# A change to a kernel

A Trainium2 kernel in Tile. Each change is traced through the code before it is run; then its result is given, and at the end why.

## The kernel

This version passes the check below.

~~~python
import math
from contextlib import ExitStack
import concourse.bass as bass
import concourse.tile as tile
from concourse import mybir
from concourse.bass import ds
from concourse.masks import make_identity
from concourse._compat import with_exitstack
F32 = mybir.dt.float32
I32 = mybir.dt.int32
AF = mybir.ActivationFunctionType
ALU = mybir.AluOpType
AX = mybir.AxisListType
PSUM = bass.MemoryType.PSUM
DRAM = bass.MemoryType.DRAM
P = 128
D = 128
GT = 8
GE = GT * P
W = 128
WG = 512
GL = 4
NB = 4
HB = 6
OB = 3
EG = 2
XB = 4
FB = 4
EP = 51
EPS = 1e-5
def batches_of(n_nodes):
    batches = []
    n0 = 0
    while n0 < n_nodes:
        nt = min(NB, (n_nodes - n0) // P)
        rows = P if nt else n_nodes - n0
        nt = max(nt, 1)
        batches.append((n0, rows, nt))
        n0 += rows * nt
    return batches
def last_groups(n_nodes, n_edges):
    ng = -(-n_edges // GE)
    groups = []
    for end in range(NB * P, n_nodes + NB * P, NB * P):
        share = min(end / n_nodes, 1.0)
        edges = share * n_edges + 5 * math.sqrt(n_edges * share * (1 - share)) + 16
        groups.append(min(ng - 1, -(-math.ceil(edges) // GE) - 1))
    return groups
def starts_needed(n_nodes, n_edges):
    ng = -(-n_edges // GE)
    need = [0] * ng
    for b, e in enumerate(last_groups(n_nodes, n_edges)):
        for g in range(e + 1, ng):
            need[g] = min((b + 1) * NB * P, n_nodes)
    return need
@with_exitstack
def kernel_body(
    ctx: ExitStack,
    tc: tile.TileContext,
    n_edges: int,
    x: bass.AP,
    src_t: bass.AP,
    dst_t: bass.AP,
    ef_t: bass.AP,
    need: bass.AP,
    w_rel_t: bass.AP,
    w_root_t: bass.AP,
    b_rel: bass.AP,
    we1: bass.AP,
    be1: bass.AP,
    we2: bass.AP,
    be2: bass.AP,
    wn1: bass.AP,
    bn1: bass.AP,
    wn2: bass.AP,
    bn2: bass.AP,
    out: bass.AP,
):
    nc = tc.nc
    N = x.shape[0]
    EF = we1.shape[0]
    assert EF <= EP == ef_t.shape[0]
    NT = src_t.shape[1]
    NG = NT // GT
    NW = -(-N // WG)
    assert NG <= 512 and N + W <= NW * WG
    ready = last_groups(N, n_edges)
    NBT = len(ready)
    batches = [(b * NB * P, min(NB, -(-(N - b * NB * P) // P))) for b in range(NBT)]
    FG = min(NG, NBT + FB)
    def rows_of(ap, n0, rows, nt):
        return ap[n0 : n0 + rows * nt, :].rearrange("(t p) d -> p t d", p=rows)
    def all_rows(t, rows, nt):
        return t.unsqueeze(1).to_broadcast([P, NB, D])[:rows, :nt, :]
    const = ctx.enter_context(tc.tile_pool(name="const", bufs=1))
    dram = ctx.enter_context(tc.tile_pool(name="dram", bufs=1, space=DRAM))
    def single(shape, name, dtype=F32):
        return const.tile(shape, dtype, name=name)
    h0_d = dram.tile([N, D], F32, name="h0_d")
    h1_d = dram.tile([N, D], F32, name="h1_d")
    agg = single([P, NW * WG], "agg")
    keep = single([P, -(-N // P), D], "keep")
    src_sb = single([P, NT], "src_sb", I32)
    rel = single([P, NG, GT], "rel")
    base_i = single([1, NG], "base_i", I32)
    bad_i = single([1, 1], "bad_i", I32)
    w_root_sb, w_rel_sb = single([D, D], "w_root_sb"), single([D, D], "w_rel_sb")
    we1_sb, we2_sb = single([EF, D], "we1_sb"), single([D, D], "we2_sb")
    wn1_sb, wn2_sb = single([D, D], "wn1_sb"), single([D, D], "wn2_sb")
    be1_sb, bn1_sb = single([D, 1], "be1_sb"), single([D, 1], "bn1_sb")
    be2_sb = single([P, D], "be2_sb")
    b_rel_r, bn2_r = single([1, NB, D], "b_rel_r"), single([1, NB, D], "bn2_r")
    ident, iota = single([P, P], "ident"), single([P, WG], "iota")
    eps, ones_c, ones_r = single([P, 1], "eps"), single([P, 1], "ones_c"), single([1, P], "ones_r")
    zero = single([P, 1], "zero")
    with (
        tc.tile_pool(name="fast", bufs=1) as fp,
        tc.tile_pool(name="fast_ps", bufs=1, space=PSUM) as pp,
    ):
        def many(n, shape, name, dtype=F32):
            return [fp.tile(shape, dtype, name=f"{name}{i}") for i in range(n)]
        base_f, need_f, count = (many(1, [1, NG], n)[0] for n in ("base_f", "need_f", "count"))
        inside_n, = many(1, [P, 1], "inside_n")
        total, = many(1, [1, 2], "total")
        hs = many(HB, [P, GT, D], "hs")
        oh = many(OB, [P, GT, W], "oh")
        ef = many(2, [P, EG * GE], "ef")
        dst_i = ef[1][:, :NT].bitcast(I32).rearrange("p (g t) -> p g t", t=GT)
        hid = many(2, [P, GT * P], "hid")
        st, mv = many(2, [P, NB, 6], "st"), many(2, [P, NB, 2], "mv")
        sd, rs, nm = many(2, [P, NB], "sd"), many(2, [P, NB], "rs"), many(2, [P, NB], "nm")
        stn, mvn = many(3, [P, NB, 6], "stn"), many(3, [P, NB, 2], "mvn")
        sdn, rsn, nmn = (many(3, [P, NB], n) for n in ("sdn", "rsn", "nmn"))
        xt = many(XB, [P, NB, D], "xt")
        hT = many(1, [P, NB, P], "hT")
        h0 = many(3, [P, NB, D], "h0")
        h1 = h0[:2]
        hid2 = many(1, [P, NB * P], "hid2")
        ot = xt[:3]
        assert NT <= EG * GE
        io_b, ap0, ap1, b3 = (pp.tile([P, WG], F32, name=f"bank{i}") for i in range(4))
        hp_b, wp_b = (pp.tile([P, 2 * WG], F32, name=f"pair{i}") for i in range(2))
        io, ap = io_b[:, :W], [ap0[:, :W], ap1[:, :W]]
        op = b3.rearrange("p (t d) -> p t d", d=D)
        wp = wp_b.rearrange("p (t d) -> p t d", d=D)
        tp = wp_b[:, :WG].rearrange("p (t d) -> p t d", d=P)
        rp = wp_b[:, WG:].rearrange("p (t d) -> p t d", d=D)
        b4 = hp_b[:, :WG]
        AB = len(ap)
        V, A, T, G, S = nc.vector, nc.scalar, nc.tensor, nc.gpsimd, nc.sync
        sems, counts, seen, done = {}, {}, {}, {}
        def inc(ins, sem, by=1):
            if sem not in sems:
                sems[sem], counts[sem] = tc.alloc_semaphore(f"s_{sem}"), 0
            ins.then_inc(sems[sem], by)
            counts[sem] += by
            return sem, counts[sem]
        def at(engine, *needs):
            best = {}
            for need_ in needs:
                if need_ is not None:
                    best[need_[0]] = max(best.get(need_[0], 0), need_[1])
            for sem, n in best.items():
                if n > seen.get((engine.engine, sem), 0):
                    seen[engine.engine, sem] = n
                    engine.wait_ge(sems[sem], n)
        tiles_of = [min(GT, -(-(n_edges - g * GE) // P)) for g in range(NG)]
        def fetch(layer, g):
            k = layer * NG + g
            at(G, done["src", 0 if g < 8 else 1], done.get(("ap", k - HB)))
            if layer:
                at(G, *(done["h1 out", b] for b in range(max(0, NBT - 2), NBT)))
            elif g >= FG:
                at(G, *(done["h0 out", b] for b in range(max(0, NBT - 3), NBT)))
            for t in range(tiles_of[g]):
                ins = G.indirect_dma_start(
                    out=hs[k % HB][:, t, :], out_offset=None,
                    in_=h1_d if layer else x if g < FG else h0_d,
                    in_offset=bass.IndirectOffsetOnAxis(
                        ap=src_sb[:, g * GT + t : g * GT + t + 1], axis=0
                    ),
                )
                done["hs", k] = inc(ins, f"hs{k % HB}", 16)
        def compare(layer, g):
            n = tiles_of[g]
            k = layer * NG + g
            at(V, done.get(("ap", k - OB)), done["rel"])
            return V.tensor_tensor(
                oh[k % OB][:, :n, :],
                io.unsqueeze(1).to_broadcast([P, n, W]),
                rel[:, g, :n].unsqueeze(2).to_broadcast([P, n, W]),
                ALU.is_equal,
            )
        def stats(xr, n, rows, st_, mv_, sd_, free):
            at(V, *free)
            for t in range(n):
                ins = V.bn_stats(st_[:rows, t, :], xr[:rows, t, :])
            at(V, inc(ins, "dve"))
            for t in range(n):
                ins = V.bn_aggr(mv_[:rows, t, :], st_[:rows, t, :])
            at(A, inc(ins, "dve"))
            ins = A.activation(sd_[:rows, :n], mv_[:rows, :n, 1], AF.Sqrt, bias=eps[:rows])
            return inc(ins, "act")
        def scales(n, rows, mv_, sd_, rs_, nm_, deviations):
            at(V, deviations)
            ins = V.reciprocal(rs_[:rows, :n], sd_[:rows, :n])
            at(V, inc(ins, "dve"))
            ins = V.scalar_tensor_tensor(
                nm_[:rows, :n], mv_[:rows, :n, 0], -1.0, rs_[:rows, :n], op0=ALU.mult, op1=ALU.mult
            )
            return inc(ins, "dve")
        def normalized(h, xr, n, rows, rs_, nm_):
            for t in range(n):
                ins = A.activation(
                    h[:rows, t, :], xr[:rows, t, :], AF.Relu,
                    bias=nm_[:rows, t : t + 1], scale=rs_[:rows, t : t + 1],
                )
            return inc(ins, "act")
        pending, later, clock = [], [], [0]
        def push(unit):
            clock[0] += 1
            unit[0]()
            while pending:
                pending.pop()()
            pending.append(unit[1])
            while later and later[0][0] <= clock[0]:
                later.pop(0)[1]()
        def norm(g, c):
            n = min(NB, tiles_of[g] - c * NB)
            xr = hs[g % HB][:, c * NB : (c + 1) * NB, :]
            dev = []
            def first():
                dev.append(stats(xr, n, P, st[c], mv[c], sd[c], (done["hs", g], done.get(("h", c)))))
            def second():
                at(A, scales(n, P, mv[c], sd[c], rs[c], nm[c], *dev))
                done["h", c] = done["h of", g] = normalized(xr, xr, n, P, rs[c], nm[c])
            return first, second
        def load(g):
            n = min(EG, NG - g)
            e = ef[g // EG % 2]
            at(S, done.get(("hp", g - EG - 1)), done["inside"])
            ins = S.dma_start(out=e[:EP, : n * GE], in_=ef_t[:, g * GE : (g + n) * GE])
            done["ef", g // EG] = inc(ins, f"ef{g // EG % 2}", 16)
        def hidden(g):
            n = tiles_of[g] * P
            at(T, done["ef", g // EG], done.get(("hid", g - 1)), done["const"])
            e = ef[g // EG % 2][:EF, g % EG * GE : (g % EG + 1) * GE]
            for c in range(0, n, WG):
                m = min(WG, n - c)
                ins = T.matmul(hp_b[:, c : c + m], we1_sb, e[:, c : c + m], start=True, stop=True)
            done["hp", g] = inc(ins, "pe")
            at(A, done["hp", g], done.get(("wp", g - 2)))
            ins = A.activation(hid[g % 2][:, :n], hp_b[:, :n], AF.Silu, bias=be1_sb)
            done["hid", g] = inc(ins, "act")
        def weigh(g):
            n = tiles_of[g]
            at(T, done["hid", g], done.get(("msg", g - 1)), done["keep", NBT - 1])
            for t in range(n):
                ins = T.matmul(
                    wp[:, t, :], hid[g % 2][:, t * P : (t + 1) * P], we2_sb, start=True, stop=True
                )
            done["wp", g] = inc(ins, "pe")
            compare(1, g)
            at(V, done["wp", g])
            w, h = wp[:, :n, :], hs[(NG + g) % HB][:, :n, :]
            ins = V.tensor_add(w, w, be2_sb.unsqueeze(1).to_broadcast([P, n, D]))
            at(V, inc(ins, "dve"), done["hs", NG + g])
            done["msg", g] = inc(V.tensor_mul(h, w, h), "dve")
        def scatter(layer, g):
            k = layer * NG + g
            if layer:
                at(T, done["msg", g])
            else:
                at(T, done["h of", g] if g < FG else done["hs", k], done["oh", k])
            at(T, done.get(("add", k - AB)))
            for t in range(tiles_of[g]):
                ins = T.matmul(
                    ap[k % AB], hs[k % HB][:, t, :], oh[k % OB][:, t, :],
                    start=(t == 0), stop=(t == tiles_of[g] - 1),
                )
            done["ap", k] = inc(ins, "pe")
        firsts = {}
        def add(layer, g):
            k = layer * NG + g
            if g % GL == 0:
                _, firsts[k] = nc.values_load_multi_w_load_instructions(
                    base_i[0:1, g : min(g + GL, NG)],
                    engines=[mybir.EngineType.DVE], min_val=0, max_val=N - 1,
                )
            at(V, done["ap", k], done.get(("add", k - 1)), done["agg"])
            window = agg[:, ds(firsts[k - g % GL][g % GL], W)]
            done["add", k] = inc(V.tensor_add(window, window, ap[k % AB]), "dve")
            return done["add", k]
        def node_dma(b, sb, dram_, sem, load, second=None):
            n0, nt = batches[b]
            whole = min(nt, (N - n0) // P)
            if whole:
                parts = [(S, sb[:, :whole, :], rows_of(dram_, n0, P, whole))]
            else:
                parts = []
            if whole < nt:
                left = N - n0 - whole * P
                parts.append((second or S, sb[:left, whole, :], dram_[n0 + whole * P : N, :]))
            for engine, chip, memory in parts:
                o, i = (chip, memory) if load else (memory, chip)
                last = inc(engine.dma_start(out=o, in_=i), sem, 16)
            return last
        def node_load(b):
            at(S, done.get(("kept", b - XB)))
            done["xt", b] = node_dma(b, xt[b % XB], x, f"xt{b % XB}", True)
        def node_root(b):
            n0, nt = batches[b]
            xr, h, i = xt[b % XB], h0[b % 3], b % 2
            dev = []
            def first():
                dev.append(
                    stats(xr, nt, P, stn[i], mvn[i], sdn[i], (done["xt", b], done.get(("h0", b - 2))))
                )
            def second():
                at(A, scales(nt, P, mvn[i], sdn[i], rsn[i], nmn[i], *dev))
                at(A, done.get(("h0 out", b - 3)), done.get(("tp", b - 3)))
                done["h0", b] = normalized(h, xr, nt, P, rsn[i], nmn[i])
                at(S, done["h0", b])
                done["h0 out", b] = node_dma(b, h, h0_d, f"h0out{b % 3}", False)
                at(T, done["h0", b], done.get(("hT", b - 1)), done["ident"])
                for t in range(nt):
                    ins = T.transpose(tp[:, t, :], h[:, t, :], ident)
                done["tp", b] = inc(ins, "pe")
                later.append((clock[0] + 2, lambda: node_root_b(b)))
            return first, second
        def node_root_b(b):
            n0, nt = batches[b]
            at(A, done["tp", b], done.get(("rp", b - 1)))
            done["hT", b] = inc(A.copy(hT[0][:, :nt, :], tp[:, :nt, :]), "act")
            later.append((clock[0] + 1, lambda: node_root_c(b)))
        def node_root_c(b):
            n0, nt = batches[b]
            at(T, done["hT", b], done.get(("kept", b - 1)), done["const"])
            for t in range(nt):
                ins = T.matmul(rp[:, t, :], hT[0][:, t, :], w_root_sb, start=True, stop=True)
            done["rp", b] = inc(ins, "pe")
            later.append((clock[0] + 2, lambda: node_root_d(b)))
        def node_root_d(b):
            n0, nt = batches[b]
            t0 = n0 // P
            at(V, done["rp", b])
            ins = V.tensor_add(keep[:, t0 : t0 + nt, :], rp[:, :nt, :], xt[b % XB][:, :nt, :])
            done["kept", b] = inc(ins, "dve")
            if b + XB < NBT:
                node_load(b + XB)
        def node_sum(b):
            n0, nt = batches[b]
            t0 = n0 // P
            at(T, done.get(("keep", b - 1)), done["const"], done["ones"])
            T.matmul(op[:, :nt, :], ones_r, b_rel_r[:, :nt, :], start=True, stop=False)
            at(T, done["add", ready[b]])
            for t in range(nt):
                s = n0 + t * P
                ins = T.matmul(
                    op[:, t, :], agg[:, s : s + P], w_rel_sb, start=False, stop=(t == nt - 1)
                )
            done["op", b] = inc(ins, "pe")
            at(V, done["op", b], done["kept", b])
            o = op[:, :nt, :]
            ins = V.tensor_add(o, o, keep[:, t0 : t0 + nt, :])
            done["dev", b] = stats(
                op, nt, P, stn[2], mvn[2], sdn[2], (inc(ins, "dve"), done.get(("h1", b - 1)))
            )
            ins = V.memset(agg[:, n0 : n0 + nt * P], 0.0)
            done["agg"] = inc(ins, "dve")
        def node_norm(b):
            n0, nt = batches[b]
            at(A, scales(nt, P, mvn[2], sdn[2], rsn[2], nmn[2], done["dev", b]))
            if b < 2:
                at(A, *(done["h0 out", b] for b in range(max(0, NBT - 3), NBT)))
            else:
                at(A, done["h1 out", b - 2], done["keep", b - 2])
            done["h1", b] = normalized(h1[b % 2], op, nt, P, rsn[2], nmn[2])
        def node_store(b):
            at(S, done["h1", b])
            if b == NBT - 1:
                at(A, done["h1", b])
            done["h1 out", b] = node_dma(b, h1[b % 2], h1_d, f"h1out{b % 2}", False, A)
        def node_keep(b):
            n0, nt = batches[b]
            t0 = n0 // P
            at(V, done["h1", b])
            ins = V.tensor_add(keep[:, t0 : t0 + nt, :], op[:, :nt, :], h1[b % 2][:, :nt, :])
            done["keep", b] = inc(ins, "dve")
        def node_hidden(b):
            n0, nt = batches[b]
            m = nt * P
            at(T, done["add", NG + ready[b]], done.get(("ot", b - 1)), done["keep", NBT - 1])
            ins = T.matmul(b3[:, :m], wn1_sb, agg[:, n0 : n0 + m], start=True, stop=True)
            at(A, inc(ins, "pe"), done.get(("out mm", b - 1)))
            ins = A.activation(hid2[0][:, :m], b3[:, :m], AF.Silu, bias=bn1_sb)
            done["hid2", b] = inc(ins, "act")
        def node_out(b):
            n0, nt = batches[b]
            t0 = n0 // P
            at(T, done["hid2", b])
            T.matmul(op[:, :nt, :], ones_r, bn2_r[:, :nt, :], start=True, stop=False)
            for t in range(nt):
                ins = T.matmul(
                    op[:, t, :], hid2[0][:, t * P : (t + 1) * P], wn2_sb,
                    start=False, stop=(t == nt - 1),
                )
            done["out mm", b] = inc(ins, "pe")
            at(V, done["out mm", b], done.get(("out", b - 3)))
            o = ot[b % 3][:, :nt, :]
            ins = V.tensor_add(o, op[:, :nt, :], keep[:, t0 : t0 + nt, :])
            done["ot", b] = inc(ins, "dve")
        def node_out_store(b):
            at(S, done["ot", b])
            if b == NBT - 1:
                at(A, done["ot", b])
            done["out", b] = node_dma(b, ot[b % 3], out, f"out{b % 3}", False, A)
        with tc.tile_critical():
            first = min(8, NG) * GT
            done["src", 0] = inc(S.dma_start(out=src_sb[:, :first], in_=src_t[:, :first]), "src0", 16)
            ins = S.dma_start(out=dst_i, in_=dst_t.rearrange("p (g t) -> p g t", t=GT))
            done["dst"] = inc(ins, "dst", 16)
            if first < NT:
                ins = S.dma_start(out=src_sb[:, first:], in_=src_t[:, first:])
            done["src", 1] = inc(ins, "src1", 16) if first < NT else done["src", 0]
            for b in range(min(XB, NBT)):
                node_load(b)
            done["need"] = inc(S.dma_start(out=need_f, in_=need), "need", 16)
            for t, ap_ in (
                (w_root_sb, w_root_t), (b_rel_r, b_rel.unsqueeze(1).to_broadcast([1, NB, D])),
                (w_rel_sb, w_rel_t), (we1_sb, we1), (we2_sb, we2),
                (wn1_sb, wn1), (wn2_sb, wn2), (be1_sb, be1), (bn1_sb, bn1),
                (be2_sb, be2.to_broadcast([P, D])),
                (bn2_r, bn2.unsqueeze(1).to_broadcast([1, NB, D])),
            ):
                done["const"] = inc(S.dma_start(out=t, in_=ap_), "const", 16)
            ins = G.iota(
                iota, pattern=[[1, WG]], base=0, channel_multiplier=0,
                allow_small_or_imprecise_dtypes=True,
            )
            done["iota"] = inc(ins, "pool")
            at(G, inc(G.memset(ident, 0.0), "pool"))
            ins = G.affine_select(
                out=ident, in_=ident, compare_op=ALU.not_equal, fill=1.0, base=0,
                pattern=[[-1, P]], channel_multiplier=1,
            )
            done["ident"] = inc(ins, "pool")
            at(A, inc(V.memset(zero, 0.0), "dve"))
            done["agg"] = inc(A.copy(agg, zero.to_broadcast([P, NW * WG])), "act")
            V.memset(eps, EPS)
            V.memset(ones_c, 1.0)
            done["ones"] = inc(V.memset(ones_r, 1.0), "dve")
            at(A, done["ones"])
            at(V, done["iota"])
            V.tensor_copy(io, iota[:, :W])
            at(V, done["dst"])
            V.tensor_copy(base_i, dst_i[0:1, :, 0])
            ins = V.tensor_copy(base_f, dst_i[0:1, :, 0])
            at(T, inc(ins, "dve"), done["ones"])
            ins = T.matmul(b4[:, :NG], ones_r, base_f, start=True, stop=True)
            base_ps = inc(ins, "pe")
            at(V, base_ps)
            ins = V.tensor_sub(rel, dst_i, b4[:, :NG].unsqueeze(2).to_broadcast([P, NG, GT]))
            done["rel"] = inc(ins, "dve")
            def check_a():
                room = ef[0][:, :NT].rearrange("p (g t) -> p g t", t=GT)
                at(V, done["rel"], done["need"])
                ins = V.tensor_scalar(room, rel, 0.0, None, op0=ALU.is_ge)
                at(V, inc(ins, "dve"))
                ins = V.scalar_tensor_tensor(room, rel, float(W), room, op0=ALU.is_lt, op1=ALU.mult)
                at(V, inc(ins, "dve"))
                V.tensor_reduce(inside_n, room, AX.XY, ALU.add)
                ins = V.tensor_tensor(count, base_f, need_f, ALU.is_lt)
                at(V, inc(ins, "dve"))
                ins = V.tensor_reduce(total[:, 1:2], count, AX.X, ALU.add)
                at(T, inc(ins, "dve"))
                ins = T.matmul(b4[0:1, :1], ones_c, inside_n, start=True, stop=True)
                done["inside"] = inc(ins, "pe")
            def check_b():
                at(V, done["inside"])
                ins = V.tensor_scalar(total[:, 0:1], b4[0:1, :1], -1.0, float(n_edges), op0=ALU.mult, op1=ALU.add)
                at(V, inc(ins, "dve"))
                ins = V.tensor_add(total[:, 0:1], total[:, 0:1], total[:, 1:2])
                at(V, inc(ins, "dve"))
                done["checked"] = inc(V.tensor_copy(bad_i, total[:, 0:1]), "dve")
            beside = {0: {}, 1: {}}
            def plan(layer, g, what):
                beside[layer].setdefault(min(max(g, 0), NG), []).append(what)
            for layer, parts in (
                (0, (node_sum, node_norm, node_keep, node_store)),
                (1, (node_hidden, node_out, node_out_store)),
            ):
                begin = 0 if layer else FG
                for b in range(NBT):
                    begin = max(begin, ready[b] + 1)
                    for i, part in enumerate(parts):
                        plan(layer, begin + i, lambda b=b, part=part: part(b))
                    begin += len(parts) - 1
            plan(0, FG, check_a)
            plan(0, FG + 1, check_b)
            for g in range(0, min(2 * EG, NG), EG):
                plan(0, max(NG - 8, FG + 2), lambda g=g: load(g))
            for g in range(min(2, NG)):
                plan(0, max(NG - 7, FG + 2), lambda g=g: hidden(g))
            nothing = (lambda: None, lambda: None)
            for layer in range(2):
                fetch(layer, 0)
                if layer:
                    weigh(0)
                else:
                    done["oh", 0] = inc(compare(0, 0), "dve")
                for g in range(NG):
                    k = layer * NG + g
                    if g + 1 < NG:
                        fetch(layer, g + 1)
                    if not layer:
                        if g + 1 < NG:
                            compared = compare(0, g + 1)
                            if not g:
                                done["oh", 1] = inc(compared, "dve")
                        if g < FG:
                            for c in range(-(-tiles_of[g] // NB)):
                                push(norm(g, c))
                            push(node_root(g) if g < NBT else nothing)
                        if g:
                            done["oh", k + 1] = add(0, g - 1)
                        scatter(0, g)
                    else:
                        if g:
                            add(1, g - 1)
                        if 2 * EG <= g + 3 < NG and (g + 3) % EG == 0:
                            load(g + 3)
                        if g + 2 < NG:
                            hidden(g + 2)
                        scatter(1, g)
                        if g + 1 < NG:
                            weigh(g + 1)
                    for what in beside[layer].get(g, ()):
                        what()
                add(layer, NG - 1)
                for what in beside[layer].get(NG, ()):
                    what()
            G.drain()
            for b in range(max(0, NBT - 3), NBT):
                at(S, done["out", b])
    with (
        tc.tile_pool(name="slow", bufs=1) as sp,
        tc.tile_pool(name="slow_ps", bufs=1, space=PSUM) as pp,
    ):
        def norm_relu(xt, rows, nt):
            st = sp.tile([P, NB, 6], F32, name="st")
            mv = sp.tile([P, NB, 2], F32, name="mv")
            for t in range(nt):
                nc.vector.bn_stats(st[:rows, t, :], xt[:rows, t, :])
                nc.vector.bn_aggr(mv[:rows, t, :], st[:rows, t, :])
            sd = sp.tile([P, NB], F32, name="sd")
            nc.scalar.activation(sd[:rows, :nt], mv[:rows, :nt, 1], AF.Sqrt, bias=eps[:rows])
            rs = sp.tile([P, NB], F32, name="rs")
            nc.vector.reciprocal(rs[:rows, :nt], sd[:rows, :nt])
            nm = sp.tile([P, NB], F32, name="nm")
            nc.vector.scalar_tensor_tensor(
                nm[:rows, :nt], mv[:rows, :nt, 0], -1.0, rs[:rows, :nt], op0=ALU.mult, op1=ALU.mult
            )
            h = sp.tile([P, NB, D], F32, name="h")
            for t in range(nt):
                nc.scalar.activation(
                    h[:rows, t, :], xt[:rows, t, :], AF.Relu,
                    bias=nm[:rows, t : t + 1], scale=rs[:rows, t : t + 1],
                )
            return h
        def all_edges(h_d, weighted):
            nc.vector.memset(agg, 0.0)
            with tc.For_i(0, NG, 1) as g:
                idx = sp.tile([P, GT], I32, name="idx")
                nc.sync.dma_start(out=idx, in_=src_t[:, ds(g * GT, GT)])
                to_i = sp.tile([P, GT], I32, name="to_i")
                nc.sync.dma_start(out=to_i, in_=dst_t[:, ds(g * GT, GT)])
                to = sp.tile([P, GT], F32, name="to")
                nc.vector.tensor_copy(to, to_i)
                hs = sp.tile([P, GT, D], F32, name="hs")
                for t in range(GT):
                    nc.gpsimd.indirect_dma_start(
                        out=hs[:, t, :], out_offset=None, in_=h_d,
                        in_offset=bass.IndirectOffsetOnAxis(ap=idx[:, t : t + 1], axis=0),
                    )
                if weighted:
                    ef = sp.tile([EF, GE], F32, name="ef")
                    nc.sync.dma_start(out=ef, in_=ef_t[:EF, ds(g * GE, GE)])
                    for c in range(0, GT, NB):
                        hp = pp.tile([P, NB * P], F32, name="hp")
                        nc.tensor.matmul(
                            hp, we1_sb, ef[:, c * P : (c + NB) * P], start=True, stop=True
                        )
                        hid = sp.tile([P, NB * P], F32, name="hid")
                        nc.scalar.activation(hid, hp, AF.Silu, bias=be1_sb)
                        wp = pp.tile([P, NB, D], F32, name="wp")
                        for t in range(NB):
                            nc.tensor.matmul(
                                wp[:, t, :], hid[:, t * P : (t + 1) * P], we2_sb,
                                start=True, stop=True,
                            )
                        msg = sp.tile([P, NB, D], F32, name="msg")
                        nc.vector.tensor_add(msg, wp, all_rows(be2_sb, P, NB))
                        nc.vector.tensor_mul(hs[:, c : c + NB, :], msg, hs[:, c : c + NB, :])
                for w in range(NW):
                    off = sp.tile([P, GT], F32, name="off")
                    nc.vector.tensor_scalar_add(off, to, float(-w * WG))
                    oh = sp.tile([P, GT, WG], F32, name="oh")
                    nc.vector.tensor_tensor(
                        oh,
                        iota.unsqueeze(1).to_broadcast([P, GT, WG]),
                        off.unsqueeze(2).to_broadcast([P, GT, WG]),
                        ALU.is_equal,
                    )
                    ap = pp.tile([P, WG], F32, name="ap")
                    for t in range(GT):
                        nc.tensor.matmul(
                            ap, hs[:, t, :], oh[:, t, :], start=(t == 0), stop=(t == GT - 1)
                        )
                    part = agg[:, w * WG : (w + 1) * WG]
                    nc.vector.tensor_add(part, part, ap)
        bad = nc.values_load(bad_i[0:1, 0:1], min_val=0, max_val=NT * P + NG)
        with tc.If(bad > 0):
            for n0, rows, nt in batches_of(N):
                xt = sp.tile([P, NB, D], F32, name="xt")
                nc.sync.dma_start(out=xt[:rows, :nt, :], in_=rows_of(x, n0, rows, nt))
                h = norm_relu(xt, rows, nt)
                nc.sync.dma_start(out=rows_of(h0_d, n0, rows, nt), in_=h[:rows, :nt, :])
                tp = pp.tile([P, NB, P], F32, name="tp")
                for t in range(nt):
                    nc.tensor.transpose(tp[:, t, :rows], h[:rows, t, :], ident[:rows, :rows])
                hT = sp.tile([P, NB, P], F32, name="hT")
                nc.scalar.copy(hT[:, :nt, :rows], tp[:, :nt, :rows])
                rp = pp.tile([P, NB, D], F32, name="rp")
                nc.tensor.matmul(
                    rp[:rows, :nt, :], ones_r[:, :rows], b_rel_r[:, :nt, :], start=True, stop=False
                )
                for t in range(nt):
                    nc.tensor.matmul(
                        rp[:rows, t, :], hT[:, t, :rows], w_root_sb, start=False, stop=(t == nt - 1)
                    )
                nc.vector.tensor_add(
                    keep[:rows, n0 // P : n0 // P + nt, :], rp[:rows, :nt, :], xt[:rows, :nt, :]
                )
            all_edges(h0_d, False)
            for n0, rows, nt in batches_of(N):
                op = pp.tile([P, NB, D], F32, name="op")
                for t in range(nt):
                    s = n0 + t * rows
                    nc.tensor.matmul(
                        op[:rows, t, :], agg[:, s : s + rows], w_rel_sb, start=True, stop=True
                    )
                kt = keep[:rows, n0 // P : n0 // P + nt, :]
                nc.vector.tensor_add(kt, op[:rows, :nt, :], kt)
                h = norm_relu(keep[:, n0 // P : n0 // P + nt, :], rows, nt)
                nc.sync.dma_start(out=rows_of(h1_d, n0, rows, nt), in_=h[:rows, :nt, :])
                nc.vector.tensor_add(kt, kt, h[:rows, :nt, :])
            all_edges(h1_d, True)
            for n0, rows, nt in batches_of(N):
                m = rows * nt
                hp = pp.tile([P, NB * P], F32, name="hp")
                nc.tensor.matmul(hp[:, :m], wn1_sb, agg[:, n0 : n0 + m], start=True, stop=True)
                hid = sp.tile([P, NB * P], F32, name="hid")
                nc.scalar.activation(hid[:, :m], hp[:, :m], AF.Silu, bias=bn1_sb)
                op = pp.tile([P, NB, D], F32, name="op")
                nc.tensor.matmul(
                    op[:rows, :nt, :], ones_r[:, :rows], bn2_r[:, :nt, :], start=True, stop=False
                )
                for t in range(nt):
                    nc.tensor.matmul(
                        op[:rows, t, :], hid[:, t * rows : (t + 1) * rows], wn2_sb,
                        start=False, stop=(t == nt - 1),
                    )
                ot = sp.tile([P, NB, D], F32, name="ot")
                nc.vector.tensor_add(
                    ot[:rows, :nt, :], op[:rows, :nt, :], keep[:rows, n0 // P : n0 // P + nt, :]
                )
                nc.sync.dma_start(out=rows_of(out, n0, rows, nt), in_=ot[:rows, :nt, :])
def kernel(**inputs):
    import numpy as np
    import concourse.bacc as bacc
    from concourse.bass_utils import run_bass_kernel_spmd
    a = {k: np.asarray(v) for k, v in inputs.items()}
    n_edges = a["src"].shape[0]
    pad = -n_edges % GE
    def by_tile(v, fill):
        return np.pad(v, (0, pad), constant_values=fill).reshape(-1, P).T
    arrays = {
        "x": a["x"],
        "src_t": by_tile(a["src"], 0),
        "dst_t": by_tile(a["dst"], -1),
        "ef_t": np.pad(a["edge_attr_50"].T, ((0, EP - a["edge_attr_50"].shape[1]), (0, pad))),
        "need": np.array([starts_needed(a["x"].shape[0], n_edges)], np.float32),
        "w_rel_t": a["L0_gnn_W_rel"].T,
        "w_root_t": a["L0_gnn_W_root"].T,
        "b_rel": a["L0_gnn_b_rel"].reshape(1, -1),
        "we1": a["L1_gnn_We1"],
        "be1": a["L1_gnn_be1"].reshape(-1, 1),
        "we2": a["L1_gnn_We2"],
        "be2": a["L1_gnn_be2"].reshape(1, -1),
        "wn1": a["L1_gnn_Wn1"],
        "bn1": a["L1_gnn_bn1"].reshape(-1, 1),
        "wn2": a["L1_gnn_Wn2"],
        "bn2": a["L1_gnn_bn2"].reshape(1, -1),
    }
    arrays = {f"in_{k}": np.ascontiguousarray(v) for k, v in arrays.items()}
    nc = bacc.Bacc("TRN2", target_bir_lowering=False, num_devices=1)
    args = [
        nc.dram_tensor(k, v.shape, mybir.dt.from_np(v.dtype), kind="ExternalInput").ap()
        for k, v in arrays.items()
    ]
    args.append(nc.dram_tensor("out_x", a["x"].shape, F32, kind="ExternalOutput").ap())
    with tile.TileContext(nc) as tc:
        kernel_body(tc, n_edges, *args)
    r = run_bass_kernel_spmd(nc, [arrays], core_ids=[0])
    return r.results[0]["out_x"]
~~~

## The check

Each version is built for the chip and then run in the instruction-level simulator with its race detector on. The run must end, and the outputs must be finite and agree with the reference within bounds. A version can fail by a data race, a semaphore race, a deadlock, NaN or inf, wrong values, a read of memory that it has not written, or a refusal by the build. The simulator fills memory that was never written with NaN and refuses most reads of bytes that still belong to an earlier tile. Tile gives a tile its slot at its first write; tiles of one tag take their slots in the order in which the code first writes them, while other ready work may be reordered; a deadlock over slots is found when the kernel is built.

## Change 1, to the kernel above

~~~diff
--- before.py
+++ after.py
@@ -26,6 +26,7 @@
 EG = 2
 XB = 4
 FB = 4
+FL = 4
 EP = 51
 EPS = 1e-5
 def batches_of(n_nodes):
@@ -165,6 +166,7 @@
                     seen[engine.engine, sem] = n
                     engine.wait_ge(sems[sem], n)
         tiles_of = [min(GT, -(-(n_edges - g * GE) // P)) for g in range(NG)]
+        flight = []
         def fetch(layer, g):
             k = layer * NG + g
             at(G, done["src", 0 if g < 8 else 1], done.get(("ap", k - HB)))
@@ -172,7 +174,10 @@
                 at(G, *(done["h1 out", b] for b in range(max(0, NBT - 2), NBT)))
             elif g >= FG:
                 at(G, *(done["h0 out", b] for b in range(max(0, NBT - 3), NBT)))
+            landed = {}
             for t in range(tiles_of[g]):
+                n = len(flight)
+                at(G, flight[n - FL] if n >= FL else None)
                 ins = G.indirect_dma_start(
                     out=hs[k % HB][:, t, :], out_offset=None,
                     in_=h1_d if layer else x if g < FG else h0_d,
@@ -180,7 +185,9 @@
                         ap=src_sb[:, g * GT + t : g * GT + t + 1], axis=0
                     ),
                 )
-                done["hs", k] = inc(ins, f"hs{k % HB}", 16)
+                flight.append(inc(ins, f"gather{n % FL}", 16))
+                landed[n % FL] = flight[-1]
+            done["hs", k] = list(landed.values())
         def compare(layer, g):
             n = tiles_of[g]
             k = layer * NG + g
@@ -230,7 +237,7 @@
             xr = hs[g % HB][:, c * NB : (c + 1) * NB, :]
             dev = []
             def first():
-                dev.append(stats(xr, n, P, st[c], mv[c], sd[c], (done["hs", g], done.get(("h", c)))))
+                dev.append(stats(xr, n, P, st[c], mv[c], sd[c], (*done["hs", g], done.get(("h", c)))))
             def second():
                 at(A, scales(n, P, mv[c], sd[c], rs[c], nm[c], *dev))
                 done["h", c] = done["h of", g] = normalized(xr, xr, n, P, rs[c], nm[c])
@@ -264,14 +271,14 @@
             at(V, done["wp", g])
             w, h = wp[:, :n, :], hs[(NG + g) % HB][:, :n, :]
             ins = V.tensor_add(w, w, be2_sb.unsqueeze(1).to_broadcast([P, n, D]))
-            at(V, inc(ins, "dve"), done["hs", NG + g])
+            at(V, inc(ins, "dve"), *done["hs", NG + g])
             done["msg", g] = inc(V.tensor_mul(h, w, h), "dve")
         def scatter(layer, g):
             k = layer * NG + g
             if layer:
                 at(T, done["msg", g])
             else:
-                at(T, done["h of", g] if g < FG else done["hs", k], done["oh", k])
+                at(T, *([done["h of", g]] if g < FG else done["hs", k]), done["oh", k])
             at(T, done.get(("add", k - AB)))
             for t in range(tiles_of[g]):
                 ins = T.matmul(
~~~

### Trace

1. The diff, hunk by hunk.
 - `FL = 4`: a new module constant.
 - `flight = []`: a Python list beside `tiles_of`.
 - `fetch`: before each gather, `at(G, flight[n - FL] if n >= FL else None)`, with a new dict `landed`.
 - `fetch`, after the gather: semaphores `hs0..hs5` become `gather0..gather3`, and `done["hs", k]` becomes a list of (semaphore, value) pairs.
 - `norm`: the tuple for `stats` unpacks that list.
 - `weigh`: V's wait unpacks it.
 - `scatter`: T's wait unpacks it, or a one-element list holding `done["h of", g]`.
 No tile, PSUM bank or shape is altered.

2. Names. `FL` is at module level; the other constants are `GL`, `FB` and so on, with no clash. `n` inside `fetch` is a new local; that function used `k`, `t`, `g`, `b`, `layer` and `ins`, and no `n`. `flight` is only appended to and indexed, so the closure needs no `nonlocal`. `landed` is created at each call before the loop. `at` skips `None`, by `if need_ is not None`. These close.

3. First trips, with a full group of 8 tiles. `fetch(0, 0)`: n = 0..3 emits no throttle wait and increments gather0..gather3 to 16 each. At n = 4, `flight[0]` is ("gather0", 16), so G waits for gather0 >= 16 and then issues a gather that raises it to 32. n = 5, 6, 7 do the same on gather1..3. At the end `landed` is {0: (gather0, 32), 1: (gather1, 32), 2: (gather2, 32), 3: (gather3, 32)}. `fetch(0, 1)`: n = 8 waits for gather0 >= 32, and the group ends with all four at 64... the value needs a check: two gathers per semaphore per group add 32, so 32 + 32 = 64 is right.

4. Question: can `at` drop a throttle wait through `seen`? G's entry for gather0 holds 16 when 32 is asked for, and each later request on that semaphore is 16 higher. The test `n > seen.get(...)` is true each time, so every gather from n = 4 on has its wait. The `n` in `at` is a local of `at`, separate from `fetch`'s.

5. Question: does a wait on four last values cover all eight gathers? The Trainium skill's page on DMA bandwidth and descriptors says that only the full 16 shows all data landed, and warns that two DMAs in flight on one semaphore can fill each other's count. Here n and n + 4 share a semaphore, and n + 4 is issued only after G has seen n's full count. So at most one gather per semaphore is in flight. gather0 >= 32 means gather 0 supplied 16 and gather 4 supplied 16. The four pairs therefore cover t = 0..7 exactly.

6. Question: what of a short last group? With `tiles_of[g]` = 3, `landed` has three keys, one for each gather; with 5, the key of t = 0 is overwritten by t = 4's higher value on the same semaphore. A following layer starts with n not a multiple of 4, yet the key is `n % FL` and the value comes from `counts`, both global. Nothing assumes that group starts align. `tiles_of` is at least 1, because NG is the count of groups that hold edges, so the list is not empty.

7. Question: is this a semaphore race, since V or T may wait for gather0 >= 32 while G has gone on to push it to 64? The wait is a `wait_ge`, and no code clears these semaphores. The gather that raises gather0 from 32 is issued after G's own wait for 32. So its increments come after the ones that reach 32, and cannot stand in for them. Only the first two gathers on gather0 can meet the wait. Closed by `at(G, flight[n - FL] if n >= FL else None)`.

8. Old users of the `hs` semaphores. `done["hs", ...]` is read in three places: `norm`, `weigh` and `scatter`. In `norm`, `(*done["hs", g], done.get(("h", c)))` is a tuple of pairs plus perhaps `None`, and `stats` does `at(V, *free)`. In `weigh`, `*done["hs", NG + g]` follows a pair. In `scatter`, `*([done["h of", g]] if g < FG else done["hs", k])` unpacks a list on either branch, and the `oh` pair follows. No reader is left that takes the list as one pair. `norm.first` runs in `push`, after `fetch(layer, g + 1)` and hence after `fetch(layer, g)`, so the key exists. `weigh(0)` follows `fetch(1, 0)`.

9. Slot reuse of `hs`, 6 buffers. `fetch` k = 6 still begins with `done.get(("ap", k - HB))`, that is ("ap", 0), the last matmul on buffer 0. Before that matmul T waited either for `h of`, whose A passes follow V's `stats` on the full list, or for the list itself, or for `msg`, whose V instruction waited on the list. So earlier gathers into buffer 0 have landed, and its readers (V, A, T) have finished. In `norm`, the first chunk's A pass precedes the second's on the same act count, so `h of` covers both. For layer 1, V's in-place `tensor_mul` is behind `msg`. No write-after-read hole opens.

10. Does dropping the per-buffer semaphore lose an order between a gather into buffer k and one into k + 1? They write different tiles, so none is needed. Gathers within one group write different `t` slices. The DRAM sources keep their waits: `h1 out` for layer 1, `h0 out` for g >= FG, and x is an input.

11. Deadlock. The new G waits are for G's own earlier DMAs. Those wait on nothing after issue: the Trainium skill says DMA engines do not wait on semaphores. So a throttle wait always ends. G blocking longer delays later gathers only; what G waits for beyond that (`ap`, `src`, `h0 out`, `h1 out`) is as before and depends only on gathers issued earlier in G's order: ("ap", k - 6) needs group k - 6, long issued. The iota, memset and `affine_select` on G come before the first gather, so `done["ident"]` and `done["iota"]` are not held back. No cycle.

12. Resources. Six semaphores go and four come, so the 256 are under less pressure. Per-semaphore totals rise by 6/4, as 2 * NT * 16 / 4 against / 6; a semaphore's maximum is left open here, so nothing is built on it. Each wait is a separate `wait_ge`, a form already used on G, V and T. SWDGE posts all 16 increments whatever the shape.

13. End of kernel. `G.drain()` stays; the final gathers were all awaited by V through `weigh`, hence before `msg`, the scatter, `add` and the outputs. The slow path uses Tile's own ordering and is not altered.

14. Weighing. The riskiest new access is V's read of `hs` in `stats` and `tensor_mul` on rotating semaphores shared by different buffers. It is closed by the wait on `flight[n - FL]`, which leaves one gather per semaphore in flight, and by `landed` keeping the last value of each. No fault remains; the forecast is that the version passes.

Verdict before the run: it passes the check (chance of passing: 92 in 100).

### Result

The version passed the check. It also gave the right result on a Trainium2 chip.

## Why change 1 passed

A near version failed with a semaphore race:

~~~text
SemaphoreRace: Pool (I-207) waits for semaphore $113 s_hs0 >= 16, which can be met by Pool (I-195) (incremented it to 16) and also by Pool (I-204) (incremented it to 64): on hardware the wait may pass after either.
~~~

From that version to this one:

~~~diff
--- before.py
+++ after.py
@@ -175,7 +175,8 @@
             elif g >= FG:
                 at(G, *(done["h0 out", b] for b in range(max(0, NBT - 3), NBT)))
+            landed = {}
             for t in range(tiles_of[g]):
-                if t:
-                    at(G, flight[-FL] if len(flight) >= FL else None)
+                n = len(flight)
+                at(G, flight[n - FL] if n >= FL else None)
                 ins = G.indirect_dma_start(
                     out=hs[k % HB][:, t, :], out_offset=None,
@@ -185,6 +186,7 @@
                     ),
                 )
-                done["hs", k] = inc(ins, f"hs{k % HB}", 16)
-                flight.append(done["hs", k])
+                flight.append(inc(ins, f"gather{n % FL}", 16))
+                landed[n % FL] = flight[-1]
+            done["hs", k] = list(landed.values())
         def compare(layer, g):
             n = tiles_of[g]
@@ -236,5 +238,5 @@
             dev = []
             def first():
-                dev.append(stats(xr, n, P, st[c], mv[c], sd[c], (done["hs", g], done.get(("h", c)))))
+                dev.append(stats(xr, n, P, st[c], mv[c], sd[c], (*done["hs", g], done.get(("h", c)))))
             def second():
                 at(A, scales(n, P, mv[c], sd[c], rs[c], nm[c], *dev))
@@ -270,5 +272,5 @@
             w, h = wp[:, :n, :], hs[(NG + g) % HB][:, :n, :]
             ins = V.tensor_add(w, w, be2_sb.unsqueeze(1).to_broadcast([P, n, D]))
-            at(V, inc(ins, "dve"), done["hs", NG + g])
+            at(V, inc(ins, "dve"), *done["hs", NG + g])
             done["msg", g] = inc(V.tensor_mul(h, w, h), "dve")
         def scatter(layer, g):
@@ -277,5 +279,5 @@
                 at(T, done["msg", g])
             else:
-                at(T, done["h of", g] if g < FG else done["hs", k], done["oh", k])
+                at(T, *([done["h of", g]] if g < FG else done["hs", k]), done["oh", k])
             at(T, done.get(("add", k - AB)))
             for t in range(tiles_of[g]):
~~~

At most one gather per semaphore is in flight, so each count names one gather. The place most likely to break is the throttle itself. A `wait_ge` says only that the count has been reached, not which DMA reached it.

The near version shows this. It incremented `f"hs{k % HB}"`, so all gathers of a group shared one semaphore, and waited with `at(G, flight[-FL] if len(flight) >= FL else None)`. Before t = 4 of group 0, four gathers were in flight on s_hs0, for a total of 64, and the wait asked for 16. The message says exactly this: the wait for 16 can be met by I-195 (to 16) and also by I-204 (to 64). These are likely gathers t = 0 and t = 3.

Here `f"gather{n % FL}"` gives n and n - 4 the same semaphore, and `at(G, flight[n - FL] if n >= FL else None)` makes gather n wait for n - 4 before it is issued. `landed` then keeps the last value per semaphore, so a consumer still waits for all eight gathers.

The rule comes from the message, and the Trainium skill's DMA page agrees: two DMAs in flight on one semaphore can fill each other's count. The kernel before the change shared `hs` semaphores safely, because its waits asked only for a group's full total, and the next group on that buffer was held back by `done.get(("ap", k - HB))`.

The trace in hindsight. The forecast was right. Steps 5 and 7 decided it: gather 4 is issued only after gather0 has reached 16, and gather 8 only after it has reached 32, so gather0 >= 32 needs both gathers 0 and 4. Recounted: 16 on each of the four semaphores after n = 3, 32 after n = 7, 64 after n = 15. All agree with step 3.

Step 12's `2 * NT * 16 / 4` counts padded tiles; the gathers number twice the sum of `tiles_of`, which equals it only if the last group is full, and the inputs are not printed. That step left the semaphore's maximum open; the pass and the chip run show that no limit bit for these inputs.

To carry over. When a wait for an intermediate count throttles DMAs, check that the semaphore has only one DMA in flight at that point; with several in flight, a wait is sound only when it asks for the total of everything that can have been issued on the semaphore before that total is reached.
